# A change to a kernel

A Trainium2 kernel in raw Bass. Each change is traced through the code before it is run; then its result is given, and at the end why.

## The inputs

From the reference program:

~~~python
kernel_name = 'mk_gnn_resnorm_d4_gnn_r32_0d0b38'
~~~

The reference program's inputs, by name, type and shape:

~~~text
x: float32 [625, 512]
src: int32 [10000]
dst: int32 [10000]
edge_attr_8: float32 [10000, 8]
edge_attr_8_n2: float32 [10000, 8]
node_vec1: float32 [625, 1]
L0_gnn_Wqkv: float32 [512, 1536]
L0_gnn_bqkv: float32 [1536]
L0_gnn_Wo: float32 [512, 512]
L0_gnn_bo: float32 [512]
L0_gnn_ln1_g: float32 [512]
L0_gnn_ln1_b: float32 [512]
L0_gnn_W1: float32 [512, 2048]
L0_gnn_b1: float32 [2048]
L0_gnn_W2: float32 [2048, 512]
L0_gnn_b2: float32 [512]
L0_gnn_ln2_g: float32 [512]
L0_gnn_ln2_b: float32 [512]
L1_gnn_f_w1: float32 [64, 16]
L1_gnn_f_b1: float32 [16]
L1_gnn_f_w2: float32 [16, 16]
L1_gnn_f_b2: float32 [16]
L1_gnn_s1_w: float32 [4, 16, 512]
L1_gnn_s1_b: float32 [4, 512]
L1_gnn_b1_w: float32 [4, 16, 512]
L1_gnn_b1_b: float32 [4, 512]
L1_gnn_wq: float32 [4, 512, 512]
L1_gnn_bq: float32 [4, 512]
L1_gnn_wk: float32 [4, 512, 512]
L1_gnn_bk: float32 [4, 512]
L1_gnn_wv: float32 [4, 512, 512]
L1_gnn_bv: float32 [4, 512]
L1_gnn_wo: float32 [4, 512, 512]
L1_gnn_bo: float32 [4, 512]
L1_gnn_s2_w: float32 [4, 16, 512]
L1_gnn_s2_b: float32 [4, 512]
L1_gnn_b2_w: float32 [4, 16, 512]
L1_gnn_b2_b: float32 [4, 512]
L1_gnn_m_w1: float32 [4, 512, 512]
L1_gnn_m_b1: float32 [4, 512]
L1_gnn_m_w2: float32 [4, 512, 512]
L1_gnn_m_b2: float32 [4, 512]
L2_gnn_W1: float32 [512, 64]
L2_gnn_b1: float32 [64]
L2_gnn_W2: float32 [64, 512]
L2_gnn_b2: float32 [512]
L3_gnn_Ws: float32 [8, 512, 64]
L3_gnn_Wb: float32 [8, 64]
L3_gnn_a_w: float32 [8, 128]
L3_gnn_a_b: float32 [8]
~~~

## The kernel

This version passes the check below. Parts that the changes do not touch are left out, as marked.

~~~python
import concourse.bass as bass
from concourse import mybir
from contextlib import ExitStack
NODES, EDGES, D = 625, 10000, 512
TILE = 125
NT = NODES // TILE
CHUNKS = EDGES // TILE
FT = D // 128
DH0, H0 = 64, 8
FF0 = 4 * D // 128
LAYERS, H1, DH1 = 4, 4, 128
COND, NFREQ = 16, 32
HID2 = 64
H3, DH3 = 8, 64
STACK = 6 * COND
CONTRACT = STACK + 4
BIASES = 3 + 2 * LAYERS
BROWS = 3 * BIASES
EPS = 1e-5
BIG = 1.0e30
HALF = 4
GROUPS = CHUNKS // HALF
HALF_W = 314
W = 2 * HALF_W
COLS = {}
_n = 0
for _name, _width in (("ln1_g", FT), ("ln1_b", FT), ("ln2_g", FT), ("ln2_b", FT), ("bq", FT), ("bk", FT), ("b1", FF0),
                      ("f_b1", 1), ("f_b2", 1), ("freq", 1), ("turn", 1), ("angle", 1), ("part_c", 2), ("part_w", 2), ("part_b", 2),
                      ("layers", LAYERS * 3 * FT)):
    COLS[_name] = _n
    _n += _width
NCOLS = _n
BQ, BK, MB1 = (FT * k for k in range(3))
class PsumRing:
    def __init__(self, ps, filled, evacuated, keys):
        self.ps, self.filled, self.evacuated = ps, filled, evacuated
        self.order = {k: n for n, k in enumerate(keys)}
    def view(self, key, p=TILE, p0=0):
        s = self.order[key] % 4
        return self.ps[p0:p0 + p, 1024 * s:1024 * s + 1024]
    def halves(self, key, p=TILE, p0=0):
        return self.view(key, p, p0).rearrange("p (b c) -> p b c", b=2)[:, :, 0:HALF_W]
    def blocks(self, key, n, p=TILE):
        return self.view(key, p).rearrange("p (b c) -> p b c", c=128)[:, 0:n, 0:TILE]
    def claim(self, pe, key):
        n = self.order[key]
        if n >= 4:
            pe.wait_ge(self.evacuated[n % 4], n // 4)
    def fill(self, matmul):
        matmul.then_inc(self.filled, 1)
    def wait_filled(self, eng, key):
        eng.wait_ge(self.filled, self.order[key] + 1)
    def release(self, key, instruction):
        instruction.then_inc(self.evacuated[self.order[key] % 4], 1)
    def wait_evacuated(self, eng, key):
        n = self.order[key]
        eng.wait_ge(self.evacuated[n % 4], n // 4 + 1)
class BankPlan(PsumRing):
    def __init__(self, ps, filled, evacuated, keys):
        super().__init__(ps, filled, evacuated, [k for k, _ in keys])
        self.banks = dict(keys)
        self.turn, self.before = {}, {}
        counts, holder = [0] * 8, {}
        for key, banks in keys:
            self.before[key] = list(dict.fromkeys(holder[b] for b in banks if b in holder))
            counts[banks[0]] += 1
            self.turn[key] = counts[banks[0]]
            holder.update((b, key) for b in banks)
    def view(self, key, p=TILE, p0=0):
        first = self.banks[key][0]
        return self.ps[p0:p0 + p, 512 * first:512 * (first + len(self.banks[key]))]
    def claim(self, pe, key):
        for earlier in self.before[key]:
            self.wait_evacuated(pe, earlier)
    def release(self, key, instruction):
        instruction.then_inc(self.evacuated[self.banks[key][0]], 1)
    def wait_evacuated(self, eng, key):
        eng.wait_ge(self.evacuated[self.banks[key][0]], self.turn[key])
class Chain:
    def __init__(self, semaphore):
        self.semaphore, self.count = semaphore, 0
    def __call__(self, eng, instruction):
        instruction.then_inc(self.semaphore, 1)
        self.count += 1
        eng.wait_ge(self.semaphore, self.count)
def build(nc, x, src_t, dst_t, attr_a, attr_b, noise, cols_d,
          w_qkv, w_o0, w_up0, w_down0, rows0, bias_rows, bias_pick,
          f_w1, f_w2, cond_w, wq, wk, wv, wo, m_w1, m_w2, rows1,
          c_w1, c_w2, c_b2, ws3, aw3, wb3, ab3, out):
    f32, bf16, f16 = mybir.dt.float32, mybir.dt.bfloat16, mybir.dt.float16
    i32 = mybir.dt.int32
    ALU, ACT, AX = mybir.AluOpType, mybir.ActivationFunctionType, mybir.AxisListType
    logits_d = nc.dram_tensor("logits_scratch", (NODES * NODES, H0), f32, kind="Internal").ap()
    v0_d = nc.dram_tensor("value_scratch", (NODES, D), f32, kind="Internal").ap()
    c2_d = nc.dram_tensor("counts_scratch", (TILE, NT * W), f32, kind="Internal").ap()
    x1_d = nc.dram_tensor("block_input_scratch", (NODES, D), f32, kind="Internal").ap()
    with ExitStack() as ctx:
        def sem(name):
# ... lines 99 to 105 stand in the diff
            return nc.alloc_sbuf_tensor_at(name, shape, dt, offset=arena_at + 4 * offset)
        def at(offset, *dims, p=128, p0=0):
            size = 1
            for d in dims:
                size *= d
            flat = arena[p0:p0 + p, offset:offset + size]
            if len(dims) == 1:
                return flat
            names = "abcd"[:len(dims)]
            return flat.rearrange("p (" + " ".join(names) + ") -> p " + " ".join(names), **dict(zip(names, dims)))
        def halves(row):
            return row.rearrange("p (b c) -> p b c", b=2)
        def tiled(row):
            return row[:, 0:row.shape[1] // TILE * TILE].rearrange("p (b c) -> p b c", c=TILE)
        R_X, R_Y, R_V, R_Q, R_K, R_O = (2560 * k for k in range(6))
        R_P = 15360
        R_PT = R_P + 2 * NT * W
        R_LC = R_PT + 2 * NT * W
        R_C = R_LC + NT * W
        R_W = R_C + NT * W
        R_B = R_W + 6 * FT * D
        X = at(R_X, NT, D, p=TILE)
        YT = at(R_Y, FT, W)
        V = at(R_V, NT, D, p=TILE)
        XN = V
        QT = at(R_Q, FT, W)
        KT = at(R_K, FT, W)
        OT = at(R_O, FT, W)
        P = at(R_P, 2, NT, W, p=TILE)
        PT = at(R_PT, 2, NT, W, p=TILE)
        LC = at(R_LC, NT, W, p=TILE)
        C2 = at(R_C, NT, W, p=TILE)
        R_ROWS = R_B + 32
        ROWS = at(R_ROWS, 1, D, p=TILE)
        BPARTS = at(R_ROWS + D, D // 2, p=BROWS).bitcast(bf16)
        BPICK = at(R_ROWS + D + D // 2, (BIASES * TILE + 1) // 2, p=BROWS).bitcast(bf16)[:, 0:BIASES * TILE].rearrange("p (b n) -> p b n", n=TILE)
        WQKV = at(R_P, FT, 3 * D)
        STAGE = [at(R_W + 5000 * n, NODES, H0, p=TILE) for n in range(2)]
        R_ATTR = R_P + 6 * HALF * D
        R_MASK = R_ATTR + CHUNKS * H0
        MASK = at(R_MASK, NT * W // 2, p=TILE).bitcast(bf16).rearrange("p (j n) -> p j n", j=NT)
        R_Q0 = R_X + 4 * HALF * D
        R_K0 = R_Q0 + FT * W
        R_AFTER_K0 = R_K0 + FT * W
        QT0, KT0 = at(R_Q0, FT, W), at(R_K0, FT, W)
        WO0 = at(R_W + 8192, FT, D)
        TEMP = at(R_W + 10000, 3, W, p=TILE)
        ATTR = at(R_ATTR, 2, CHUNKS * H0, p=TILE)
        AHEAD = 7
# ... lines 155 to 177 stand in the diff
        def slot_of(group):
            return group if group < len(SLOTS) else group - len(SLOTS) + REUSED
        def values_behind_logits(group):
            return AHEAD_V + (group - 3) // 2 if group % 2 and 3 <= group < 3 + 2 * (GROUPS - AHEAD_V) else None
        def landing(group):
            if group < EARLY_V:
                return "values_early", 16 * HALF * EARLY_V
            return f"values_late{group - EARLY_V}", 16 * HALF
        HT0 = at(R_V, FF0, W)
        UP_CHUNKS = FF0 // 4
        UPW = [at(R_P + 2 * FT * D * n, FT, D) for n in range(2)]
        UPL = [over(f"up_low{n}", R_P + 2 * FT * D * n, [128, FT, D], f32r) for n in range(2)]
        UPH = [over(f"up_high{n}", R_P + 2 * FT * D * n + FT * D, [128, FT, D], f32r) for n in range(2)]
        YH0 = over("up_input_high", R_P + 4 * FT * D, [128, FT, W], f32r)
        DNW = [at(R_W + 2 * FT * D * n, FT, D) for n in range(2)]
        DNL = [over(f"down_low{n}", R_W + 2 * FT * D * n, [128, FT, D], f32r) for n in range(2)]
        DNH = [over(f"down_high{n}", R_W + 2 * FT * D * n + FT * D, [128, FT, D], f32r) for n in range(2)]
        HL0 = [over(f"hidden0_low{n}", R_V + 4 * W * n, [128, 4, W], f32r) for n in range(4)]
        HH0 = [over(f"hidden0_high{n}", R_P + 4 * W * n, [128, 4, W], f32r) for n in range(4)]
        EARLY = 6
        SLOT = {"wq": 2, "wk": 0, "wv": 1, "wo": 2, "m1": 0, "m2": 1}
        WEIGHT = [at(R_W + 2 * FT * D * n, FT, D) for n in range(3)]
        WLOW = [over(f"weight_low{n}", R_W + 2 * FT * D * n, [128, FT, D], f32r) for n in range(3)]
        WHIGH = [over(f"weight_high{n}", R_W + 2 * FT * D * n + FT * D, [128, FT, D], f32r) for n in range(3)]
        YL, YH = over("input_low", R_Y, [128, FT, W], f32r), over("input_high", R_PT, [128, FT, W], f32r)
        YL2 = over("input_low2", R_Q, [128, FT, W], f32r)
        QL, KL = over("query_low", R_Q, [128, FT, W], f32r), over("key_low", R_K, [128, FT, W], f32r)
        QH, KH = (over(name, R_C + 4 + 2 * W * n, [128, 2, W], f32r) for n, name in enumerate(("query_high", "key_high")))
        OL, OH = over("attended_low", R_O, [128, FT, W], f32r), over("attended_high", R_Y, [128, FT, W], f32r)
        HL, HH = over("hidden_low", R_O, [128, FT, W], f32r), over("hidden_high", R_K, [128, FT, W], f32r)
        HT = OT
        XIN = at(R_Q, NT, D, p=TILE)
        WS3, WS3_SLOT = WEIGHT[2], 2
        OT3 = at(R_O, FT, W)
        HIDR = at(R_K, NT, HID2 + 1, p=TILE)
        AGT = at(R_K + 512, W, p=HID2 + 1)
        FG = at(R_K + 1200, W, p=2 * H3)
        PICKG = at(R_W, H3, TILE, p=2 * H3)
        AW = at(R_P, 2, D)
        WA = at(R_P + 1024, FT, 2, H3)
        WA_PROD = at(R_P + 1152, D)
        CONST_FG = at(R_P + 1664, 2 * H3, p=1)
        ONES = at(R_P + 1700, W, p=1)
        WAH, WAL = (over(name, R_P + 2400 + 64 * n, [128, FT, 2 * H3], f32r) for n, name in enumerate(("head_weight_high", "head_weight_low")))
        cols = sbuf("cols", [128, NCOLS])
        ident = sbuf("ident", [128, 128])
        iota16 = sbuf("iota_row", [128, W], f16)
        src_i = sbuf("src_idx", [TILE, CHUNKS], i32)
        dst_i = sbuf("dst_idx", [TILE, CHUNKS], i32)
        src_f = sbuf("src_f", [TILE, CHUNKS])
        dst_f = sbuf("dst_f", [TILE, CHUNKS])
        pair_f = sbuf("pair_f", [TILE, CHUNKS])
        pair_i = sbuf("pair_idx", [TILE, CHUNKS], i32)
        lg_ring = sbuf("logit_ring", [TILE, 4, HALF * H0])
        sum_ring = sbuf("edge_logits", [TILE, 2, HALF * H0])
        gmax = sbuf("attr_max", [TILE, 2])
        zero16 = sbuf("zero16", [1, 512], bf16)
        warm = sbuf("warm", [1, 1])
        stats = sbuf("bn_stats", [TILE, NT, 6])
        mv = sbuf("mean_var", [TILE, NT, 2])
        rstd = sbuf("rstd", [TILE, NT])
        vare = sbuf("var_eps", [TILE, NT])
        centre = sbuf("mean_rstd", [TILE, NT])
        lnc = sbuf("ln_consts", [TILE, 2])
        shift = sbuf("minus_mean_rstd", [TILE, NT])
        negm = sbuf("neg_max", [TILE, 2, NT])
        psums = sbuf("prob_sums", [TILE, 2, NT])
        rinv = sbuf("prob_rinv", [TILE, 2, NT])
        has1 = sbuf("has_edge_src", [TILE, NT])
        has2 = sbuf("has_edge_dst", [TILE, NT])
        negm0 = sbuf("neg_max0", [TILE, 3])
# ... lines 249 to 255 stand in the diff
        mask_word = sbuf("mask_word_f", [1, GROUPS // 4])
# ... lines 257 to 264 stand in the diff
        NOISE, PHASE, TURNS, EMB = (at(R_P + 6144 + 640 * k, W, p=2 * NFREQ) for k in range(4))
        HIDC = at(R_P + 6144 + 640 * 4, W, p=COND)
        CONDF = at(R_P + 6144 + 640 * 5, W, p=STACK)
        CONDH = at(R_P + 6144 + 640 * 6, W // 2, p=STACK).bitcast(bf16)
        RAW = at(R_C, 4 * D, p=CONTRACT)
        RAWH = at(R_C + 4 * D, 2 * D, p=CONTRACT).bitcast(bf16)
# ... lines 271 to 276 stand in the diff
        S = {}
        def sig(name):
            if name not in S:
                S[name] = sem(name)
            return S[name]
        def ring(name, keys):
            return PsumRing(ps, sig(name + "_filled"), [sig(f"{name}_evacuated{s}") for s in range(4)], keys)
        def bank_plan(name, keys):
            return BankPlan(ps, sig(name + "_filled"), [sig(f"{name}_evacuated{s}") for s in range(8)], keys)
        PAIRS = [(0, 1), (2, 3), (4,)]
        X_PARTS = ("x_first", "x_second", "x_second", "x_third", "x_third")
        LAYER_NORMS, BACK_NORMS = 3 * NT, (3 + 2 * LAYERS) * NT
        A = ring("front", [("t", k) for k in range(FT)] + [("v", n) for n in range(3)]
                 + [(n, k) for k in range(FT - 1) for n in "qk"]
                 + [("hid",), ("q", FT - 1), ("k", FT - 1), ("cond",)]
                 + [("s", j, h) for j in range(NT) for h in range(H0)]
                 + [("at", k) for k in range(FT)] + [("o", n) for n in range(3)]
                 + [("c1", j) for j in range(NT)]
                 + [("t2", k) for k in range(FT)]
                 + [("up", f) for f in range(FF0)] + [("down", n) for n in range(3)])
        def turned(h):
            return [("pt", h, j) for j in range(NT)]
        def attention(i):
            def scores(h):
                return [("s", i, h, t) for t in range(NT)]
            def turns(h):
                return [("pt", i, h, j) for j in range(NT)]
            return ([("q", i, 0), ("q", i, 1), ("k", i, 0), ("k", i, 1)] + scores(0) + [("q", i, 2), ("k", i, 2)] + scores(1)
                    + [("q", i, 3), ("k", i, 3)] + [("v", i, n) for n in range(3)]
                    + turns(0) + scores(2) + [("av", i, 0)] + turns(1) + scores(3) + [("av", i, 1)]
                    + turns(2) + [("av", i, 2)] + turns(3) + [("av", i, 3)])
        def both(s):
            return (2 * s, 2 * s + 1)
        def normed(name, i, n, a, b, c, d):
            def one(s, half):
                return (2 * s + half,)
            if name is None:
                return [(("c", i, n, 0), both(b)), (("c", i, n, 1), both(d)), (("c", i, n, 2), both(a)),
                        (("t", i, n, 0), one(c, 0)), (("t", i, n, 1), one(c, 1)), (("c", i, n, 3), both(d)),
                        (("t", i, n, 2), one(b, 0)), (("c", i, n, 4), both(a)), (("t", i, n, 3), one(b, 1)),
                        (("t", i, n, 4), one(d, 0))]
            layer = i if n == 2 else i - 1
            def total(t):
                return ((name, layer, t), one(a, t % 2))
            def factors(t):
                return (("c", i, n, t), both((b, d)[t % 2]))
            def turned_input(t):
                return (("t", i, n, t), one(c, t % 2))
            return [total(0), factors(0), total(1), factors(1), total(2), turned_input(0), factors(2),
                    total(3), turned_input(1), factors(3), total(4), turned_input(2), factors(4), turned_input(3), turned_input(4)]
        plan = normed(None, 0, 1, 0, 1, 2, 3)
        turn_slots = [0, 2, 1, 3]
        for i in range(LAYERS):
            keys = attention(i)
            plan += [(k, both(turn_slots[n % 4])) for n, k in enumerate(keys)]
            z = [turn_slots[(len(keys) + n) % 4] for n in range(4)]
            slots = [z[0], z[1], z[2], z[3]]
            plan += normed("o", i, 2, *slots)
            after = [slots[0], slots[3], slots[1], slots[2]]
            plan += [(("m1", i, f), both(after[f])) for f in range(FT)]
            if i < LAYERS - 1:
                plan += normed("m2", i + 1, 1, *after)
                turn_slots = [after[0], after[3], after[1], after[2]]
            else:
                plan += [(("m2", i, n), both(after[n])) for n in range(3)]
        a0, a1, a2, a3 = after
        plan += list(zip([("t", 2, t) for t in range(NT)], [(2 * a3,), (2 * a3 + 1,), (2 * a0,), (2 * a0 + 1,), (2 * a1,)]))
        plan += [(("hid",), (2 * a1 + 1,)), (("agg",), both(a2)), (("h", 0), both(a3)), (("h", 1), both(a0)), (("h", 2), (2 * a1,))]
        plan += list(zip([("t", 3, t) for t in range(NT)], [(2 * a2,), (2 * a2 + 1,), (2 * a3,), (2 * a3 + 1,), (2 * a0,)]))
        plan += [(("fg",), both(a1)), (("fcol",), (2 * a0 + 1,)), (("g", 0), both(a2)), (("g", 1), both(a3)),
                 (("wx", 0), both(a0)), (("wx", 1), both(a1)), (("wx", 2), both(a2))]
        heads = [k for h in range(H3) for k in turned(h) + [("av", h)] + ([("g", h + 2)] if h + 2 < H3 else [])] + [("x", n) for n in range(3)]
        plan += [(k, both((a0, a1, a3, a2)[n % 4])) for n, k in enumerate(heads)]
        B = bank_plan("layer", plan)
        dve_chain, pool_chain = Chain(sig("dve_chain")), Chain(sig("pool_chain"))
        block = ctx.enter_context(nc.Block())
        def part_wait(eng, name):
            eng.sem_inc(sig("parted_" + name), 1)
        def rows_view(dram):
            return dram.rearrange("(t p) n -> p t n", p=TILE)
        def feat_view(dram):
            return dram.rearrange("(k p) n -> p k n", p=128)
        @block.sync
        def _(sp):
            def load(dst, src, name):
                sp.dma_start(dst, src).then_inc(sig("ld_" + name), 16)
            def node_transfer(dst, src, name):
                for part in (slice(0, 112), slice(112, TILE)):
                    sp.dma_start(dst[part], src[part]).then_inc(sig(name), 16)
            load(X[112:TILE], rows_view(x)[112:TILE], "x_first")
            for t in range(NT):
                load(X[0:112, t, :], rows_view(x)[0:112, t, :], X_PARTS[t])
            load(cols[:, :], cols_d, "cols")
            load(WQKV[:, :, 2 * D:3 * D], feat_view(w_qkv)[:, :, 2 * D:3 * D], "w_v0")
            load(dst_i[:, :], dst_t, "idx")
            load(src_i[:, :], src_t, "idx")
            load(ROWS[:, 0, :], rows0.partition_broadcast(TILE), "rows")
            load(WQKV[:, :, 0:2 * D], feat_view(w_qkv)[:, :, 0:2 * D], "w_qk0")
            load(NOISE[:, 0:NODES], noise.rearrange("n o -> o n").partition_broadcast(2 * NFREQ), "noise")
            load(fw1[:, :], f_w1, "fw")
            load(fw2[:, :], f_w2, "fw")
            load(BRAW, bias_rows, "bias")
# ... lines 379 to 387 stand in the diff
            node_transfer(rows_view(v0_d), V, "v0_stored")
            sp.wait_ge(sig("counts_ready"), NT)
            node_transfer(c2_d, at(R_C, NT * W, p=TILE), "counts_stored")
            lg_v = logits_d.rearrange("(j p s) h -> j p (s h)", j=NT, p=TILE)
            for j in range(NT):
                sp.wait_ge(sig("stage_ready"), (H0 - len(DVE_HEADS)) * (j + 1))
                sp.wait_ge(sig("stage_ready_dve"), j + 1)
                node_transfer(lg_v[j], STAGE[j % 2].rearrange("p s h -> p (s h)"), f"stage_stored{j % 2}")
            for j in range(2):
                sp.wait_ge(sig(f"stage_stored{j}"), 32 * ((NT + 1 - j) // 2))
            load(WO0, feat_view(w_o0), "wo0")
            sp.wait_ge(sig("msg_group_free"), EARLY_V)
            node_transfer(at(R_C, NT * W, p=TILE), c2_d, "counts_back")
            sp.wait_ge(sig("msg_group_free"), GROUPS)
            node_transfer(X, rows_view(x), "ld_x")
            sp.wait_ge(sig("agg_done"), 1)
            def load_up(c):
                load(UPW[c % 2], feat_view(w_up0)[:, :, D * c:D * (c + 1)], f"up{c % 2}")
            load_up(0)
            load_up(1)
            def load_down(c):
# ... lines 409 to 414 stand in the diff
                load(WEIGHT[SLOT[name]], feat_view(w_of[name][layer]), name)
            def load_row(layer):
                load(ROWS[:, 0, :], rows1[layer, :].partition_broadcast(TILE), "rows")
            def load_raw(layer):
                load(RAW, cond_w[layer, :, :], "raw")
            for c in range(2, UP_CHUNKS):
                A.wait_filled(sp, ("up", 4 * (c - 2) + 3))
                load_up(c)
                if c == 2:
                    load_raw(0)
            A.wait_filled(sp, ("up", FF0 - 1))
            sp.wait_ge(sig("hidden0_low"), 1)
            node_transfer(XIN0, rows_view(x), "ld_x0")
            sp.wait_ge(sig("down_chunk_done"), 1)
            load_down(2)
            sp.wait_ge(sig("lc_ready"), 1)
            load_weight("wq", 0)
            sp.wait_ge(sig("down_chunk_done"), 2)
            load_down(3)
            A.wait_filled(sp, ("down", 2))
            for name in ("wk", "wv"):
                load_weight(name, 0)
            load_row(0)
            sp.wait_ge(sig("x1_ready"), NT)
            node_transfer(rows_view(x1_d), X, "x1_stored")
            for i in range(LAYERS):
                B.wait_filled(sp, ("k", i, 3))
                load_weight("wo", i)
                load_weight("m1", i)
                B.wait_filled(sp, ("v", i, 2))
                load_weight("m2", i)
                B.wait_evacuated(sp, ("v", i, 2))
                if i < LAYERS - 1:
                    load_row(i + 1)
                else:
                    load(ROWS[:, 0, :], wb3.partition_broadcast(TILE), "rows")
                B.wait_filled(sp, ("s", i, 3, NT - 1))
                if i < LAYERS - 1:
                    load_raw(i + 1)
                else:
                    node_transfer(at(R_C, NT * W, p=TILE), c2_d, "ld_c2")
                if i == LAYERS - 1:
                    B.wait_filled(sp, ("av", i, H1 - 1))
                    load(AW, aw3.partition_broadcast(128), "aw")
                B.wait_filled(sp, ("o", i, NT - 1))
                if i < LAYERS - 1:
                    load_weight("wq", i + 1)
                else:
                    load(WS3, feat_view(ws3), "ws3")
                B.wait_filled(sp, ("m1", i, FT - 1))
                if i < LAYERS - 1:
                    load_weight("wk", i + 1)
                    B.wait_filled(sp, ("m2", i, NT - 1))
                    load_weight("wv", i + 1)
                else:
                    sp.wait_ge(sig("x1_stored"), 32)
                    node_transfer(XIN, rows_view(x1_d), "ld_x1")
            for pair in PAIRS:
                sp.wait_ge(sig("out_ready"), pair[-1] + 1)
                tiles = slice(pair[0], pair[-1] + 1)
                node_transfer(rows_view(out)[:, tiles, :], X[:, tiles, :], "out_stored")
            sp.wait_ge(sig("out_stored"), 32 * len(PAIRS))
        @block.gpsimd
        def _(pool):
            g = nc.gpsimd
            g.memset(zero16[:, :], 0.0).then_inc(sig("zeros_ready"), 1)
            g.memset(lnc[:, 0:1], EPS)
            g.memset(lnc[:, 1:2], -0.5)
            g.iota(iota16[:, :], pattern=[[1, W]], base=0, channel_multiplier=0,
                   allow_small_or_imprecise_dtypes=True).then_inc(sig("iota_ready"), 1)
            pool_chain(pool, g.memset(ident[:, :], 0.0))
            g.affine_select(out=ident[:, :], in_=ident[:, :], compare_op=ALU.not_equal, fill=1.0, base=0,
                            pattern=[[-1, 128]], channel_multiplier=1).then_inc(sig("ident_ready"), 1)
            def powers(sems, chain, base):
                var_ready, rstd_ready = sems
                for t in range(NT):
                    pool.wait_ge(var_ready, base + t + 1)
                    chain(pool, g.tensor_tensor(vare[:, t:t + 1], mv[:, t, 1:2], lnc[:, 0:1], ALU.add))
# ... lines 493 to 502 stand in the diff
                    c = HALF * group + u
                    g.indirect_dma_start(VG[slot][:, u, :], None, v0_d, bass.IndirectOffsetOnAxis(ap=src_i[:, c:c + 1], axis=0)
                                         ).then_inc(sig(landed[0]), 16)
            def gather_logits(group):
                for u in range(HALF):
                    c = HALF * group + u
                    g.indirect_dma_start(lg_ring[:, group % 4, u * H0:(u + 1) * H0], None, logits_d,
                                         bass.IndirectOffsetOnAxis(ap=pair_i[:, c:c + 1], axis=0)
# ... lines 511 to 517 stand in the diff
                A.wait_evacuated(pool, key)
            pool.wait_ge(sig("cond_parts_ready0"), 1)
            for group in range(BESIDE_V, COUNTS_V):
                gather_values(group)
            pool.wait_ge(sig("masks_ready"), 1)
            pool.wait_ge(sig("counts_stored"), 32)
            for group in range(COUNTS_V, EARLY_V):
                gather_values(group)
            pool.wait_ge(sig("pairs_ready"), 1)
            pool.wait_ge(sig("stage_stored1"), 32 * (NT // 2))
            gather_values(EARLY_V)
            pool.wait_ge(sig("stage_ready"), (H0 - len(DVE_HEADS)) * NT)
            pool.wait_ge(sig("stage_ready_dve"), NT)
            gather_values(EARLY_V + 1)
            pool.wait_ge(sig("stage_stored0"), 32 * (NT - NT // 2))
            for group in range(GROUPS):
                if group >= 4:
                    pool.wait_ge(sig("edge_logits_ready"), group - 3)
                gather_logits(group)
                ahead = values_behind_logits(group)
                if ahead:
                    if ahead >= len(SLOTS):
                        pool.wait_ge(sig("msg_group_free"), slot_of(ahead) + 1)
                    gather_values(ahead)
            powers(front, pool_chain, NT)
            powers(front, pool_chain, 2 * NT)
            for n in range(2 * LAYERS):
                powers(front, pool_chain, LAYER_NORMS + n * NT)
            B.wait_filled(pool, ("m1", LAYERS - 1, FT - 1))
            g.tensor_copy(PICKG, ident[0:2 * H3, H3:2 * H3].unsqueeze(2).to_broadcast([2 * H3, H3, TILE])).then_inc(sig("pick_ready"), 1)
            for n in range(2):
                powers(front, pool_chain, BACK_NORMS + n * NT)
            for t in range(NT):
                pool.wait_ge(sig("var_ready"), BACK_NORMS + 2 * NT + t + 1)
                pool_chain(pool, g.tensor_tensor(vare[:, t:t + 1], mv[:, t, 1:2], lnc[:, 0:1], ALU.add))
                pool_chain(pool, g.tensor_tensor(rstd[:, t:t + 1], vare[:, t:t + 1], lnc[:, 1:2], ALU.pow))
                g.tensor_tensor(centre[:, t:t + 1], mv[:, t, 0:1], rstd[:, t:t + 1], ALU.mult).then_inc(sig("centre_ready"), 1)
        @block.scalar
        def _(act):
            a = nc.scalar
            def col(name, k=0, p=128):
                return cols[0:p, COLS[name] + k:COLS[name] + k + 1]
            def tile_norm(k, gain, offset, name):
                A.wait_filled(act, (name, k))
                A.release((name, k), a.activation(tiled(YT[:, k, :]), A.blocks((name, k), NT, 128), ACT.Identity,
                                                  bias=col(offset, k), scale=col(gain, k)))
            def keys(k):
                A.wait_filled(act, ("k", k))
                A.release(("k", k), a.activation(halves(KT0[:, k, :]), A.halves(("k", k), 128), ACT.Identity, bias=col("bk", k)))
            act.wait_ge(sig("zeros_ready"), 1)
            a.activation(warm[:, :], zero16[:, 0:1], ACT.Identity)
            act.wait_ge(sig("ld_cols"), 16)
            for k in range(0, FT, 2):
                tile_norm(k, "ln1_g", "ln1_b", "t")
            act.wait_ge(sig("emb_ready"), 1)
            a.activation(EMB, TURNS, ACT.Sin).then_inc(sig("sin_ready"), 1)
            for k in range(FT - 1):
                keys(k)
            A.wait_filled(act, ("hid",))
            act.wait_ge(sig("sin_ready"), 1)
            A.release(("hid",), a.activation(halves(HIDC), A.halves(("hid",), COND), ACT.Silu, bias=col("f_b1", 0, COND)))
            keys(FT - 1)
            A.wait_filled(act, ("cond",))
            A.release(("cond",), a.activation(halves(CONDF), A.halves(("cond",), STACK), ACT.Identity,
                                              bias=col("f_b2", 0, STACK)))
            A.wait_evacuated(act, ("cond",))
            a.activation(CONDH, CONDF, ACT.Copy).then_inc(sig("cond_high"), 1)
            act.wait_ge(sig("cond_rest"), 1)
            a.activation(CONDH, CONDF, ACT.Copy).then_inc(sig("cond_high"), 1)
            act.wait_ge(sig("counts_done"), 1)
            for j in range(NT):
                a.activation(C2[:, j, 0:512], ps[0:TILE, 512 * j:512 * j + 512], ACT.Copy)
                a.activation(C2[:, j, 512:W], ps[0:TILE, 2560 + 128 * j:2560 + 128 * j + W - 512], ACT.Copy
                             ).then_inc(sig("counts_ready"), 1)
            for n in range(NT * H0):
                j, h = divmod(n, H0)
                if h in DVE_HEADS:
                    continue
                A.wait_evacuated(act, ("s", j, h))
                if h == 0 and j >= 2:
                    act.wait_ge(sig(f"stage_stored{j % 2}"), 32 * (j // 2))
                a.activation(STAGE[j % 2][:, :, h], TEMP[:, n % 3, 0:NODES], ACT.Identity, scale=-1.0,
                             bias=negm0[:, n % 3:n % 3 + 1]).then_inc(sig("stage_ready"), 1)
            def one_weight_high(name, weight, n):
                act.wait_ge(sig("ld_" + name), 16)
                a.activation(WHIGH[n][:, :, :], weight, ACT.Copy).then_inc(sig("lone_weight_high"), 1)
            for group in range(GROUPS):
                act.wait_ge(sig("edge_logits_ready"), group + 1)
                if group >= 4:
                    act.wait_ge(sig("msg_group_free"), group - 3)
                a.activation(PROBS[:, group % 4, :], sum_ring[:, group % 2, :], ACT.Exp).then_inc(sig("edge_probs_ready"), 1)
                if group == GROUPS - 2:
                    one_weight_high("wo0", WO0, 2)
            for k in range(FT):
                A.wait_filled(act, ("at", k))
                a.activation(tiled(OH[:, k, :]), A.blocks(("at", k), NT, 128), ACT.Copy).then_inc(sig("evacuated_high"), 1)
# ... lines 614 to 741 left out
            B.release(("hid",), a.activation(HIDR[:, :, 0:HID2], B.view(("hid",))[:, 0:NT * HID2].rearrange("p (t c) -> p t c", t=NT), ACT.Relu))
            B.wait_filled(act, ("agg",))
            B.release(("agg",), a.activation(halves(AGT), B.halves(("agg",), HID2 + 1), ACT.Copy))
# ... lines 745 to 782 left out
        def _(dve):
# ... lines 784 to 804 left out
            def onehot_group(group):
                if group >= AHEAD:
                    dve.wait_ge(sig("onehot_group_free"), group - AHEAD + 1)
                for u in range(HALF):
                    slot, c = group % AHEAD * HALF + u, HALF * group + u
# ... lines 810 to 826 left out
            v.memset(condT[STACK:CONTRACT, :], 1.0)
# ... lines 828 to 865 left out
            v.reduce_max(gmax[:, 0:1], ATTR[:, 0, :], AX.X).then_inc(sig("gmax_part"), 1)
# ... lines 867 to 872 left out
            v.tensor_reduce(gflag[:, 0, :], FLAGS.rearrange("p j (g u) -> p (j g) u", u=4), AX.X, ALU.max
                            ).then_inc(sig("flags_part"), 1)
# ... lines 875 to 880 left out
            dve.wait_ge(sig("gmax_all"), 1)
            dve_chain(dve, v.tensor_scalar(ATTR[:, 0, :], ATTR[:, 0, :], gmax[:, 1:2], None, ALU.subtract))
            dve.wait_ge(sig("flags_all"), 1)
            dve_chain(dve, v.tensor_copy(mask_f[:, :], gflag[0:1, 1, 0:GROUPS]))
            for j in range(1, NT):
                dve_chain(dve, v.scalar_tensor_tensor(mask_f[:, :], gflag[0:1, 1, GROUPS * j:GROUPS * (j + 1)], float(1 << j),
# ... lines 887 to 927 left out
            for group in range(GROUPS):
# ... lines 929 to 931 left out
                for u in range(HALF):
                    v.tensor_scalar(onehot_place(group)[:, u, :], iota16[0:TILE, :], dst_f[:, HALF * group + u:HALF * group + u + 1], None,
                                    ALU.is_equal)
                dve.wait_ge(sig(f"logits_gathered{group % 4}"), 16 * HALF * (group // 4 + 1))
                v.tensor_tensor(sum_ring[:, hf, :], lg_ring[:, group % 4, :],
                                ATTR[:, 0, HALF * H0 * group:HALF * H0 * (group + 1)], ALU.add).then_inc(sig("edge_logits_ready"), 1)
                dve.wait_ge(sig("edge_probs_ready"), group + 1)
                dve.wait_ge(sig(landing(group)[0]), landing(group)[1])
                for u in range(HALF):
# ... lines 941 to 962 left out
                A.release(("at", k), v.tensor_tensor(tiled(OL[:, k, :]), A.blocks(("at", k), NT, 128),
                                                     tiled(OH[:, k, :]).bitcast(f32), ALU.subtract))
# ... lines 965 to 1014 left out
            def raw_rest():
                v.scalar_tensor_tensor(RAW, RAWH, col("part_w", 0, CONTRACT), RAW, ALU.mult, ALU.add).then_inc(sig("raw_rest"), 1)
            def weight_parts():
                v.scalar_tensor_tensor(condw[:, :, :].rearrange("p q n -> p (q n)"), RAWH, col("part_w", 1, CONTRACT), RAW,
# ... lines 1019 to 1220 left out
            for n, pair in enumerate(PAIRS):
# ... lines 1222 to 1224 left out
                if n == 2:
                    v.memset(HIDR[:, :, HID2:HID2 + 1], 1.0).then_inc(sig("ones_ready"), 1)
# ... lines 1227 to 1296 left out
        def _(pe):
# ... lines 1298 to 1404 left out
            for group in range(GROUPS):
# ... lines 1406 to 1408 left out
                for j in range(NT):
                    with pe.If(reached(word, group, j)):
                        for u in range(group % AHEAD * HALF, group % AHEAD * HALF + HALF):
# ... lines 1412 to 1427 left out
            for group in range(GROUPS):
# ... lines 1429 to 1432 left out
                for j in range(NT):
                    with pe.If(reached(word, group, j)):
                        for u in range(HALF):
# ... lines 1436 to 1485 left out
            def condition(i, n, t):
                key, tile = ("c", i, n, t), slice(TILE * t, TILE * (t + 1))
                B.claim(pe, key)
                mm(B.view(key)[:, 0:D], condT[:, tile], condw[:, 2 * n - 2, :], start=True, stop=True)
                B.fill(mm(B.view(key)[:, D:2 * D], condT[:, tile], condw[:, 2 * n - 1, :], start=True, stop=True))
# ... lines 1491 to 1612 left out
            def hidden_rows(t):
# ... lines 1614 to 1616 left out
                view = B.view(("hid",))[:, HID2 * t:HID2 * (t + 1)]
                mm(view, BPICK[:, BIASES - 1, :], BPARTS[:, 0:HID2], start=True, stop=False)
                for c in range(FT):
                    last = mm(view, YT[:, c, TILE * t:TILE * (t + 1)], cw1[:, c, :], start=False, stop=c == FT - 1)
# ... lines 1621 to 1630 left out
            wide(B.view(("agg",), HID2 + 1), [(HIDR[:, k, :], C2[:, k, :]) for k in range(NT)], open_end=True)
            for t in range(NT):
                for place, lo, hi in ((0, 0, HALF_W), (512 - HALF_W, HALF_W, W)):
                    first, last_ = max(lo, TILE * t), min(hi, TILE * (t + 1))
                    if first < last_:
                        last = mm(B.view(("agg",), HID2 + 1)[:, place + first:place + last_], HIDR[:, t, :],
# ... lines 1637 to 1640 left out
            all_rows(B, "h", AGT.unsqueeze(1), cw2[:, :].unsqueeze(1), 1)
# ... lines 1642 to 1694 left out
def kernel(**inputs):
# ... lines 1696 to 1725 left out
    bias_rows = np.stack([L0["bo"], L0["b2"], *np.stack([L1["bo"], L1["m_b2"]], axis=1).reshape(2 * LAYERS, D),
                          np.concatenate([L2["b1"], np.zeros(D - HID2, np.float32)])])
# ... lines 1728 to 1731 left out
    arrays = dict(
# ... lines 1733 to 1739 left out
        c_w1=L2["W1"], c_w2=L2["W2"], c_b2=L2["b2"].reshape(1, D),
# ... lines 1741 to 1753 left out
~~~

## The check

Each version is built for the chip and then run in the instruction-level simulator with its race detector on. The run must end, and the outputs must be finite and agree with the reference within bounds. A version can fail by a data race, a semaphore race, a deadlock, NaN or inf, wrong values, a read of memory that it has not written, or a refusal by the build. The simulator fills memory that was never written with NaN and refuses most reads of bytes that still belong to an earlier tile. The race detector takes semaphore waits and drains, with what follows from them, as order. Queue order serves between TensorE's matmuls and transposes, except in the row-tile case below; on another engine it does not order a compute instruction's write after an earlier compute instruction's read, whatever the distance. It also counts as data races, when nothing orders them, two engines on one PSUM bank and 32-partition quadrant, reads included; two matmuls from different row tiles of one tiling mode into one bank and quadrant; and two Pool instructions in which different Q7 cores both read or both write the same 16 partitions, the cores being counted from each operand's start partition. A wait on an engine's compute instruction covers its earlier compute instructions. Most reads of SBUF or PSUM bytes last written under another tensor's name are refused, padding included.

## Change 1, to the kernel above

~~~diff
--- before.py
+++ after.py
@@ -99,7 +99,7 @@
             return ctx.enter_context(nc.semaphore(name))
         def sbuf(name, shape, dt=f32):
             return ctx.enter_context(nc.sbuf_tensor(name, shape, dt))
-        ARENA_WORDS = 48030
+        ARENA_WORDS = 48030 + 2048
         arena = sbuf("arena", [128, ARENA_WORDS])
         arena_at = nc.sbuf_base - 4 * ARENA_WORDS
         def over(name, offset, shape, dt):
@@ -155,23 +155,24 @@
         OH16 = at(R_ATTR + 2 * CHUNKS * H0, AHEAD * HALF * W, p=TILE).bitcast(bf16).rearrange("p (k r n) -> p k r n", k=2, r=AHEAD * HALF)
         f32r = mybir.dt.float32r
         OHF = [at(offset, HALF, W, p=TILE) for offset in (R_Q0, R_Q0 + HALF * W, R_X, R_X + HALF * W)]
-        PAIRED = 6
+        PAIRED = 8
         def onehot_place(group):
-            return OHF[group % 2 if group < PAIRED else group % 4]
+            return OHF[group % 2 if group < PAIRED else (group - PAIRED + 2) % 4]
         def onehot_user(group):
             if group < PAIRED:
                 return group - 2
             return max(group - 4, PAIRED - 2)
         PROBS = at(R_ROWS, 4, HALF * H0, p=TILE)
         FLAGS = at(R_P + 6144 + NODES * H0, NT, CHUNKS, p=TILE)
-        COUNTS_V, SCORES_V, LAST_STORE_V = 11, 2, 2
+        COUNTS_V, SCORES_V, LAST_STORE_V = 12, 2, 2
         EARLY_V = COUNTS_V + SCORES_V
         AHEAD_V = EARLY_V + LAST_STORE_V
         DVE_HEADS = (3, 7)
         def staged_by_act(count):
             return sum(n % H0 not in DVE_HEADS for n in range(count))
-        BESIDE_V = 3
-        SLOTS = ([R_X, R_X + 3 * HALF * D, R_AFTER_K0, R_X + HALF * D, R_X + 2 * HALF * D] + [R_P + HALF * D * n for n in range(6)]
+        BEFORE_REDUCES_V, BESIDE_V = 2, 4
+        R_BEYOND = 48030
+        SLOTS = ([R_X, R_X + 3 * HALF * D, R_AFTER_K0, R_BEYOND, R_X + HALF * D, R_X + 2 * HALF * D] + [R_P + HALF * D * n for n in range(6)]
                  + [R_MASK + NT * W // 2 + HALF * D * n for n in range(SCORES_V)] + [R_W + HALF * D * n for n in (3, 5, 0, 1, 2)])
         VG = [at(offset, HALF, D, p=TILE) for offset in SLOTS]
         REUSED = 1
@@ -249,7 +250,6 @@
         den = sbuf("den", [TILE, NT, H0])
         rden = sbuf("rden", [TILE, NT, H0])
         condT = sbuf("cond_parts", [CONTRACT, W], bf16)
-        condw = sbuf("cond_weight_parts", [CONTRACT, 4, D], bf16)
         tid = sbuf("dst_tile", [TILE, CHUNKS])
         gflag = sbuf("group_flags", [TILE, 2, NT * GROUPS])
         mask_f = sbuf("group_mask_f", [1, GROUPS])
@@ -257,8 +257,6 @@
         mask_i = sbuf("mask_words", [1, GROUPS // 4], i32)
         fw1 = sbuf("f_w1", [2 * NFREQ, COND])
         fw2 = sbuf("f_w2", [COND, STACK])
-        cw1 = sbuf("c_w1", [128, FT, HID2])
-        cw2 = sbuf("c_w2", [HID2 + 1, D])
         fcol = sbuf("f_cols", [TILE, NT, 2 * H3])
         rinv3 = sbuf("prob_rinv3", [TILE, NT, H3])
         ab = sbuf("ab3", [TILE, H3])
@@ -271,6 +269,10 @@
         BRAW = at(R_Q, D, p=BROWS)
         BRAWH = at(R_Q + D, D // 2, p=BROWS).bitcast(bf16)
         BPICKF = at(R_Q + 2 * D, BIASES * TILE, p=BROWS)
+        R_TAIL = R_BEYOND
+        condw = at(R_TAIL, 2 * D, p=CONTRACT).bitcast(bf16).rearrange("p (q n) -> p q n", n=D)
+        cw1 = at(R_TAIL + 2 * D, FT, HID2)
+        cw2 = at(R_TAIL + 2 * D + FT * HID2, D, p=HID2 + 1)
         LTMP = {"lc_half": at(R_W + 8192, NT, W, p=TILE), "lc2_half": at(R_P + 8192, NT, W, p=TILE)}
         XIN0 = at(R_Y, NT, D, p=TILE)
         ps = ctx.enter_context(nc.psum_tensor("ps", [128, 4096], f32))
@@ -379,9 +381,6 @@
             load(BPICKF, bias_pick, "bias")
             load(ATTR[:, 0, :], attr_a, "attr")
             load(ATTR[:, 1, :], attr_b, "attr")
-            load(cw1[:, :, :], feat_view(c_w1), "c")
-            load(cw2[0:HID2, :], c_w2, "c")
-            load(cw2[HID2:HID2 + 1, :], c_b2, "c")
             load(ab[:, :], ab3.partition_broadcast(TILE), "c")
             for n in range(3):
                 A.wait_evacuated(sp, ("v", n))
@@ -409,6 +408,9 @@
                 load(DNW[c % 2], feat_view(w_down0)[:, 4 * c:4 * (c + 1), :], f"down{c % 2}")
             load_down(0)
             load_down(1)
+            load(cw1[:, :, :], feat_view(c_w1), "c")
+            load(cw2[0:HID2, :], c_w2, "c")
+            load(cw2[HID2:HID2 + 1, :], c_b2, "c")
             A.wait_filled(sp, ("o", 2))
             w_of = {"wq": wq, "wk": wk, "wv": wv, "wo": wo, "m1": m_w1, "m2": m_w2}
             def load_weight(name, layer):
@@ -493,10 +495,6 @@
                     g.tensor_tensor(rstd[:, t:t + 1], vare[:, t:t + 1], lnc[:, 1:2], ALU.pow).then_inc(rstd_ready, 1)
             front = (sig("var_ready"), sig("rstd_ready"))
             powers(front, pool_chain, 0)
-            pool.wait_ge(sig("gmax_part"), 1)
-            g.partition_all_reduce(gmax[:, 1:2], gmax[:, 0:1], TILE, bass.bass_isa.ReduceOp.max).then_inc(sig("gmax_all"), 1)
-            pool.wait_ge(sig("flags_part"), 1)
-            g.partition_all_reduce(gflag[:, 1, :], gflag[:, 0, :], TILE, bass.bass_isa.ReduceOp.max).then_inc(sig("flags_all"), 1)
             def gather_values(group):
                 slot, landed = slot_of(group), landing(group)
                 for u in range(HALF):
@@ -511,7 +509,13 @@
                                          ).then_inc(sig(f"logits_gathered{group % 4}"), 16)
             pool.wait_ge(sig("v0_stored"), 32)
             pool.wait_ge(sig("ld_idx"), 32)
-            for group in range(BESIDE_V):
+            for group in range(BEFORE_REDUCES_V):
+                gather_values(group)
+            pool.wait_ge(sig("gmax_part"), 1)
+            g.partition_all_reduce(gmax[:, 1:2], gmax[:, 0:1], TILE, bass.bass_isa.ReduceOp.max).then_inc(sig("gmax_all"), 1)
+            pool.wait_ge(sig("flags_part"), 1)
+            g.partition_all_reduce(gflag[:, 1, :], gflag[:, 0, :], TILE, bass.bass_isa.ReduceOp.max).then_inc(sig("flags_all"), 1)
+            for group in range(BEFORE_REDUCES_V, BESIDE_V):
                 gather_values(group)
             A.wait_filled(pool, ("cond",))
             for key in (("hid",), ("cond",)):
~~~

### Trace

1. The hunks in order.
 - The arena grows from 48030 to 50078 words.
 - `PAIRED` goes from 6 to 8, `onehot_place` shifts, `COUNTS_V` goes from 11 to 12, and `R_BEYOND` becomes a new fourth slot. `BEFORE_REDUCES_V, BESIDE_V = 2, 4`.
 - The own buffers `condw`, `cw1`, `cw2` go, and come back as arena views at `R_TAIL = R_BEYOND`.
 - The `c_w1`, `c_w2`, `c_b2` loads move behind `load_down(1)`, while the `ab` load stays early. All four use `ld_c`.
 - On Pool, the two `partition_all_reduce` calls and their waits move behind `v0_stored`, `ld_idx` and gathers 0 and 1.

2. Does it still fit? The arena is 50078·4 = 200312 bytes. The other buffers, each rounded to 32 bytes, are as follows.
 - cols 416, ident 512, iota 1280, six index arrays 1920: 4128.
 - Rings 768, gmax 32, zero16 1024, warm 32: 5984.
 - `stats` 128, `mv` 64, rstd/vare/centre 96, lnc and shift 64, negm/psums/rinv 192, has1/has2 64, negm0 32: 6624.
 - den/rden 320, condT 1280, tid 320, gflag 800, masks 160: 9504.
 - fw1/fw2 448, fcol 320, rinv3 160, ab 32: 10464.

 The total is about 210784. The Trainium skill's SBUF page gives about 208 KiB usable, which is 212992, so roughly 2200 bytes stay free. Net growth is 8192 − 7168 = 1024.

3. Do the `over` tensors keep their addresses? `arena_at = nc.sbuf_base - 4 * ARENA_WORDS` follows the constant. The growth of 8192 bytes is a multiple of 32, so any rounding is unchanged. Offsets: `R_P` 15360, `R_PT` 21640, `R_LC` 27920, `R_C` 31060, `R_W` 34200, `R_B` 46488, `R_ROWS` 46520, BPARTS to 47288, BPICK to 47976. The last `over` on `R_W` ends at `R_B`. Words 48030 to 50077 thus belong to the arena name alone, and no name refusal can arise there.

4. Do the tail views stay inside? `condw` is 1024 words (4·512 bf16) on 100 partitions, `cw1` 256 words, `cw2` 512 words on 65 partitions. The sum is 1792 of 2048. The bitcast-and-rearrange form matches MASK. `cw2[HID2:HID2 + 1, :]` is one row at partition 64, a plain DMA target. Shapes for `condw[:, 2 * n - 2, :]`, `cw1[:, c, :]` and `cw2[:, :]` are as before.

5. Slot arithmetic. `SLOTS` has 6 + 6 + 2 + 5 = 19 entries and there are 20 groups. Group 19 maps to 19 − 19 + 1 = slot 1. `EARLY_V` = 14 and `AHEAD_V` = 16. Gathers run 0–1, 2–3, 4–11, 12–13, 14, 15, then behind logits 3, 5, 7, 9 come 16, 17, 18, 19. Every group is gathered once. `values_early` receives 14·64 = 896, and `landing` asks 16·4·14 = 896. The late names run 0 to 5, each with 64. Group 19 waits for `msg_group_free` ≥ 2, so slot 1 is free, and Pool at logits 9 needs only `edge_logits_ready` 6: no cycle.

6. Do shifted slots meet the same guards? Slots 4 and 5 (words 2048–6143) and 6–11 (`R_P`) lie behind the `("hid",)`/`("cond",)` evacuations and `cond_parts_ready0`. Slots 12 and 13 follow `masks_ready`. Slot 14 is `R_W`+6144..8191 inside `STAGE[1]`, behind `stage_stored1` ≥ 64. Slot 15 is `R_W`+10240, over TEMP, behind `stage_ready`. FLAGS (`R_P`+11144..11543) lies in slot 11, and `pool.wait_ge(sig("flags_part"), 1)` is still issued before that gather.

7. One-hot places. OHF[0] is 8192–10703, [1] 10704–13215, [2] 0–2511, [3] 2512–5023. Place 2 overlaps slots 0 and 4; place 3 overlaps slots 4 and 5. With the old `PAIRED` = 6, group 7 in place 3 would wait for user 4 while slot 5 holds group 5, which would be too weak. Now groups 0–7 alternate places 0 and 1 with user group − 2. Group 8 gets place 2 and user max(4, 6) = 6; group 9 place 3, user 6; group 10 place 0, last used by 6, user 6; group 11 place 1, user 7; group 12 place 2, user 8; group 19 place 1, last used by 15, user 15. All values in words 0–5023 are consumed by then. The wait that uses `onehot_user` is in left-out lines. User 6 is already two groups behind DVE at group 8, so no circular wait follows from it.

8. Is slot 3 finished before the tail views are written? `cw1` and `cw2` loads come after `sp.wait_ge(sig("msg_group_free"), GROUPS)` and `agg_done`, in SP's own waits. `condw` is built from RAW; `load_raw(0)` is issued after `A.wait_filled(sp, ("up", 3))`, which lies behind all aggregation on PE. A DVE wait on `ld_raw` therefore covers the last read of VG[3]. Later rewrites of `condw` meet the same readers as before. No gather reuses slot 3.

9. Does delaying the `c` loads starve a waiter? `ld_c` still reaches 64, with `ab` first. A waiter for 64 in the tail is served. Readers of `cw1` and `cw2` in `hidden_rows` and `all_rows(B, "h", ...)` are in the tail. The `ld_c` wait lines are left out; an early one could stall, but none is printed.

10. Does Pool's new order deadlock? DVE waits for `gmax_all` after its `gmax_part`. Pool now first needs `v0_stored`, hence the three v evacuations. These are keys 4–6 of ring A, ahead of every q and k. Nothing in the printed SP path to the V store waits for the reduces. The evacuation lines themselves are left out.

11. Which orders went with the moved `gmax_part`/`flags_part` waits? Gathers 0 and 1 used to follow all DVE work up to the flags reduce. Gather 0 writes 0–2047 of X, whose readers precede the transposes, YT and v, so `v0_stored` covers them. Gather 1 writes 6144–8191: V to 7679 is covered by `v0_stored`, but BRAW occupies `R_Q` = 7680–8191 on 33 partitions. Its readers are not on the printed early ACT or Pool lines, so they are presumably DVE. If they come after v's evacuation and before `gmax_part`, gather 1 would race with them; if before, `v0_stored` orders them. They must precede the q evacuation, because QT0 starts at 8192 over BRAWH and BPICKF. The deciding lines are left out and the question stays open.

12. Gathers 2 and 3 still follow both reduces. Slot 2 (13216–15263) keeps its guard, and slot 3 has no earlier user. The reduces touch only `gmax` and `gflag`, which no gather touches; DVE still waits for `gmax_all` and `flags_all`.

13. Weighing: space, slots, one-hot reuse and the tail aliasing all close. No certain fault shows. The riskiest new access that closes is the tail load over VG[3], closed by `sp.wait_ge(sig("msg_group_free"), GROUPS)`. The remaining risk is a data race of gather 1 with BRAW's reader, possible only through unseen lines. A pass is the forecast, with moderate confidence.

Verdict before the run: it passes the check (chance of passing: 62 in 100).

### Result

The version read memory that it had not written, or went out of bounds.

~~~text
RuntimeError: Attempt to read data for sbuf tensor arena (id: 6) accessed memory that's potentially conflicting with
  - weight_high2_71 (line 106, 
~~~

## Trying a fix

The message says that a read through `arena` met bytes last written as `weight_high2`; it is cut after line 106, so the reader is not shown. `weight_high2` is `WHIGH[2]`, `R_W` + 10240 to 12287, exactly the value slot with n = 5. ACT writes it through `one_weight_high("wo0", WO0, 2)` in group 18, after `msg_group_free` >= 15, which frees groups 0 to 14. Before the change that slot was entry 14 and held group 14. The inserted `R_BEYOND` makes it entry 15, holding group 15, whose reader can still be pending. The write needs count 16, which is `AHEAD_V`. Swapping n = 3 and 5 would put gather 14 over `TEMP` before `stage_ready`; moving the write to group 19 could stall an unprinted waiter. Of the other printed writers, `counts_back` (`EARLY_V` = 14, slots 12 and 13) and `ld_x` already follow their slots.

~~~diff
--- before.py
+++ after.py
@@ -612,4 +612,5 @@
                 a.activation(PROBS[:, group % 4, :], sum_ring[:, group % 2, :], ACT.Exp).then_inc(sig("edge_probs_ready"), 1)
                 if group == GROUPS - 2:
+                    act.wait_ge(sig("msg_group_free"), AHEAD_V)
                     one_weight_high("wo0", WO0, 2)
             for k in range(FT):
~~~

With the wait for 16, group 15 has released its slot before ACT writes `weight_high2`. No cycle follows: ACT has already given the probabilities of groups 0 to 18, and freeing group 15 needs nothing later from ACT. No count or space changes. What remains is what the first fault may have hidden: gather 1 over `BRAW`, an early unprinted wait on `ld_c`, and the unprinted users of the moved buffers. These weigh moderately against a pass. Chance of passing: 80 in 100.

The patched version passed the check.

The run confirms that a wait for 16 removes the refused read and that nothing behind it fails the check; it does not name the reader, and the patched version was not run on a chip. The patch cures the fault and keeps the whole change. The lines that read group 15 and raise `msg_group_free` are left out; that the count goes up by one for each group read is taken from the printed waits. Moving the write to group 19, whose own wait reaches 16, is another place, not tried.

## Why change 1 failed

A write that reuses a slot must wait until the group held there has been read, so with this counter, unless other waits already give that order, its count has to be at least that group's number plus one. ACT's wait in group 18 is not tied to the slot order: `act.wait_ge(sig("msg_group_free"), group - 3)` was just enough before the change only because the slot stood one place earlier in `SLOTS`.

A chip would be harmed too when the reader of group 15 lags (not run): the engines are ordered only through semaphores, as the Trainium skill's architecture page says, so weight data could replace group 15's values.

The trace in hindsight. Step 6 stopped short. Its addresses and its guards before the gathers hold, but it placed "Slot 15 is `R_W`+10240, over TEMP", checked only the earlier tenant, and did not ask who writes those words next. Step 8 asked about later writers for slot 3 alone, and step 3 looked for name conflicts only in words 48030 to 50077. Step 13 was then wrong that the slots close and that only gather 1 remained as a risk; the space does close.

The printed code was enough: the offset of `WHIGH` for n = 2, the call `one_weight_high("wo0", WO0, 2)` and the wait above it in the same loop all stand in it.

Step 11 left open a race of gather 1 with the reader of `BRAW`. The patched version has the same gather order and passes, so the checker finds none there. The `ld_c` waits that step 9 could not see do not stall it either.

To carry over. When an inserted slot shifts which group each later slot holds, check for every shifted slot the next writer of its bytes as well as the previous one. Where that writer is ordered by a count of freed groups, the count must be at least the new group number plus one.
